# Macaron transformer layer: half-step expert FFN, causal grouped-query attention, half-step FFN

A Trainium2 kernel in Tile, and a series of changes to it. Each change is traced through the code, then its result is given.

The kernel keeps the four batches in `xs`, runs the first expert FFN densely for batches 0 and 1, and then walks 48 attention units in a static loop. Each unit makes four `place` calls, and each call advances every generator in `running` by one step, so routing, slot assignment, expert pairs and `combine` work are woven between projections, scores and value products. Grouped FFNs rank tokens by expert with matmuls over `group.above` and `group.both`, gather rows from DRAM by index, run one expert per 128-row tile and gather the results back. TensorE does matmuls and transposes, VectorE and ScalarE evacuate PSUM, Pool does elementwise sums and indirect transfers, and SP moves most other data. Dependences follow the order in which the code issues accesses, and tagged pools with fixed slot counts bound how many tiles live at once.

## The inputs

The reference program's inputs, by name, type and shape:

~~~text
L0_attn_x: float32 [4, 512, 256]
L0_attn_wq: float32 [2048, 256]
L0_attn_wk: float32 [512, 256]
L0_attn_wv: float32 [512, 256]
L0_attn_wo: float32 [256, 2048]
L0_attn_key_weights: float32 [16]
L0_ffn_router_w: float32 [256, 8]
L0_ffn_router_b: float32 [8]
L0_ffn_expert_w: float32 [8, 256, 256]
L0_ffn_expert_b: float32 [8, 256]
L0_ffn_proj_w: float32 [256, 256]
L0_ffn_proj_b: float32 [256]
L0_ffn_norm_w: float32 [256]
~~~

## The kernel

This version passes the check below.

~~~python
import math
from contextlib import ExitStack
import concourse.bass as bass
import concourse.tile as tile
from concourse import mybir
from concourse.masks import make_causal_mask, make_identity, make_upper_triangular
from concourse._compat import with_exitstack
F32 = mybir.dt.float32
I32 = mybir.dt.int32
AF = mybir.ActivationFunctionType
ALU = mybir.AluOpType
AX = mybir.AxisListType
P = 128
B = 4
S = 512
D = 256
H = 16
KV = 4
G = H // KV
HD = 128
E = 8
NC = D // P
NT = S // P
HALF = HD // 2
BL = 32
NB = P // BL
GB = 2
NK = GB * NT
SLOTS = 2 * NK + E - 1
PAIRS = (SLOTS + 1) // 2
EH = E // 2
LN_EPS = 1e-5
RMS_EPS = 1e-6
LOWEST = -3.0e38
@with_exitstack
def macaron_kernel(ctx: ExitStack, tc: tile.TileContext, x, wq, wk, wv, wo, key_weights, router_w, router_b,
                   expert_w, expert_b, proj_w, proj_b, norm_w, cos, sin, ramp, out):
    nc = tc.nc
    const = ctx.enter_context(tc.tile_pool(name="const", bufs=1))
    work = ctx.enter_context(tc.tile_pool(name="work", bufs=2))
    small = ctx.enter_context(tc.tile_pool(name="small", bufs=3))
    psum = ctx.enter_context(tc.tile_pool(name="psum", bufs=2, space=bass.MemoryType.PSUM))
    dram = ctx.enter_context(tc.tile_pool(name="dram", bufs=1, space=bass.MemoryType.DRAM))
    xs = [const.tile([P, NT, D], F32, tag=f"x{b}", name=f"x{b}") for b in range(B)]
    rw = const.tile([P, NC, E], F32, tag="rw", name="rw")
    rb = const.tile([P, E], F32, tag="rb", name="rb")
    rmp = const.tile([P, E], F32, tag="rmp", name="rmp")
    pw = const.tile([P, NC, D], F32, tag="pw", name="pw")
    pb = const.tile([P, D], F32, tag="pb", name="pb")
    nw = const.tile([P, D], F32, tag="nw", name="nw")
    wq_sb = const.tile([P, NC, H * HD], F32, tag="wq", name="wq_sb")
    wk_sb = const.tile([P, NC, KV * HD], F32, tag="wk", name="wk_sb")
    wv_sb = const.tile([P, NC, KV * HD], F32, tag="wv", name="wv_sb")
    wo_sb = const.tile([P, H, D], F32, tag="wo", name="wo_sb")
    kws = const.tile([P, H], F32, tag="kws", name="kws")
    cos_sb = const.tile([P, S], F32, tag="cos", name="cos_sb")
    sin_sb = const.tile([P, S], F32, tag="sin", name="sin_sb")
    def load_x(b):
        nc.sync.dma_start(xs[b], x[b * S : (b + 1) * S, :].rearrange("(t p) d -> p t d", p=P))
    load_x(0)
    nc.scalar.dma_start(rw, router_w.rearrange("(c p) e -> p c e", p=P))
    nc.scalar.dma_start(rb, router_b.partition_broadcast(P))
    nc.scalar.dma_start(rmp, ramp.partition_broadcast(P))
    def experts(who, bias_queue):
        ews = [work.tile([P, EH, NC, D], F32, tag="turned", name=f"ew_{who}_{i}") for i in range(2)]
        eb = work.tile([P, E, D], F32, tag="prT", name=f"eb_{who}")
        for j in range(4):
            for c in range(NC):
                e = 2 * j
                nc.sync.dma_start(
                    ews[e // EH][:, e % EH : e % EH + 2, c, :],
                    expert_w[e : e + 2, c * P : (c + 1) * P, :].rearrange("e p f -> p e f"),
                )
        bias_queue.dma_start(
            eb.rearrange("p e f -> p (e f)"), expert_b.rearrange("e f -> (e f)").partition_broadcast(P)
        )
        return ews, eb
    dense = {0: experts(0, nc.scalar)}
    nc.scalar.dma_start(pw, proj_w.rearrange("(c p) f -> p c f", p=P))
    nc.scalar.dma_start(pb, proj_b.partition_broadcast(P))
    nc.scalar.dma_start(nw, norm_w.partition_broadcast(P))
    for b in range(1, B):
        load_x(b)
    nc.sync.dma_start(wk_sb, wk.rearrange("(c p) n -> p c n", p=P))
    nc.sync.dma_start(wv_sb, wv.rearrange("(c p) n -> p c n", p=P))
    nc.sync.dma_start(cos_sb, cos)
    nc.sync.dma_start(sin_sb, sin)
    nc.sync.dma_start(kws, key_weights.partition_broadcast(P))
    nc.sync.dma_start(wq_sb, wq.rearrange("(c p) n -> p c n", p=P))
    nc.sync.dma_start(wo_sb, wo)
    wb = dram.tile([E, P, NC + 1, D], F32, tag="wb", name="wb")
    for i in range(2):
        nc.sync.dma_start(
            wb[i * EH : (i + 1) * EH, :, :NC, :].rearrange("e p c f -> p e (c f)"),
            dense[0][0][i].rearrange("p e c f -> p e (c f)"),
        )
    nc.sync.dma_start(wb[:, :, NC, :].rearrange("e p f -> p e f"), dense[0][1])
    ident = const.tile([P, P], F32, tag="ident", name="ident")
    make_identity(nc, ident)
    mask = const.tile([P, S], F32, tag="mask", name="mask")
    nc.gpsimd.memset(mask[:, : S - P], 0.0)
    make_causal_mask(nc, mask[:, S - P :], mask_val=LOWEST)
    mhalf = const.tile([P, NT], F32, tag="mhalf", name="mhalf")
    nc.gpsimd.memset(mhalf, -0.5)
    before = const.tile([P, P], F32, tag="before", name="before")
    make_upper_triangular(nc, before, val=1.0, diag=False)
    ones = const.tile([P, P], F32, tag="ones", name="ones")
    nc.gpsimd.memset(ones, 1.0)
    tri = const.tile([P, E, E], F32, tag="tri", name="tri")
    nc.gpsimd.memset(tri, 1.0)
    nc.gpsimd.affine_select(
        out=tri, in_=tri, compare_op=ALU.is_gt, fill=0.0, base=0, pattern=[[1, E], [-1, E]], channel_multiplier=0
    )
    count = const.tile([P, P], F32, tag="count", name="count")
    nc.gpsimd.iota(count, pattern=[[1, P]], base=0, channel_multiplier=0, allow_small_or_imprecise_dtypes=True)
    tens = const.tile([P, NK], F32, tag="tens", name="tens")
    nc.gpsimd.iota(tens, pattern=[[P, NK]], base=0, channel_multiplier=0, allow_small_or_imprecise_dtypes=True)
    token = const.tile([P, NK], F32, tag="token", name="token")
    nc.gpsimd.iota(token, pattern=[[P, NK]], base=0, channel_multiplier=1, allow_small_or_imprecise_dtypes=True)
    nc.gpsimd.tensor_scalar_mul(nw, nw, 0.5)
    nc.gpsimd.tensor_scalar_mul(kws, kws, 1.0 / math.sqrt(HD))
    def layernorm(b, xn, who):
        mv = small.tile([P, NT, 2], F32, tag="mv", name=f"mv_{who}")
        rstd = small.tile([P, NT], F32, tag="rstd", name=f"rstd_{who}")
        for t in range(NT):
            st = small.tile([P, nc.vector.BN_STATS_DIM], F32, tag="st", name=f"st_{who}_{t}")
            nc.vector.bn_stats(st, xs[b][:, t, :])
            nc.vector.bn_aggr(mv[:, t, :], st)
        nc.gpsimd.tensor_scalar_add(rstd, mv[:, :, 1], LN_EPS)
        nc.gpsimd.tensor_tensor(rstd, rstd, mhalf, ALU.pow)
        yield
        for t in range(NT):
            nc.vector.tensor_scalar(
                xn[:, t, :], xs[b][:, t, :], mv[:, t, 0:1], rstd[:, t : t + 1], ALU.subtract, ALU.mult
            )
        yield
    def transposed(xn, xnT, who):
        for c in range(NC):
            pt = psum.tile([P, S], F32, tag="pt", name=f"ptx_{who}_{c}")
            for t in range(NT):
                nc.tensor.transpose(pt[:, t * P : (t + 1) * P], xn[:, t, c * P : (c + 1) * P], ident)
            nc.scalar.copy(xnT[:, c, :], pt)
    def ffn_route(f, b, group=None):
        who = f"f{f}_{b}"
        k = NT * (b - group.first) if group else 0
        if group:
            xn = work.tile([P, NT, D], F32, tag="xf", name=f"xn_{who}", bufs=1)
            xnT = work.tile([P, NC, S], F32, tag="xfT", name=f"xnT_{who}", bufs=1)
        else:
            both = work.tile([P, 2, NT * D], F32, tag="v", name=f"xn_{who}")
            xn = both[:, 0, :].rearrange("p (t d) -> p t d", d=D)
            xnT = both[:, 1, :].rearrange("p (c s) -> p c s", s=S)
        yield from layernorm(b, xn, who)
        transposed(xn, xnT, who)
        if group:
            rows = slice(k * P, (k + NT) * P)
            nc.gpsimd.dma_start(group.xn[rows, :].rearrange("(t p) d -> p t d", p=P), xn)
        yield
        pl = psum.tile([P, NT, E], F32, tag="pj", name=f"pl_{who}")
        for t in range(NT):
            for c in range(NC):
                nc.tensor.matmul(
                    pl[:, t, :], xnT[:, c, t * P : (t + 1) * P], rw[:, c, :], start=(c == 0), stop=(c == NC - 1)
                )
        yield
        def st8(n):
            return small.tile([P, NT, E], F32, tag=n, name=f"{n}_{who}", bufs=1)
        def st1(n):
            return small.tile([P, NT], F32, tag=n, name=f"{n}_{who}", bufs=1)
        def wide(a):
            return a.unsqueeze(2).to_broadcast([P, NT, E])
        ramp_b = rmp.unsqueeze(1).to_broadcast([P, NT, E])
        def pick(values, n):
            top, last = st1(f"top{n}"), st1(f"last{n}")
            hit = group.hits[:, n - 1, k : k + NT, :] if group else st8(f"hit{n}")
            nc.vector.tensor_reduce(top, values, AX.X, ALU.max)
            nc.vector.tensor_tensor(hit, values, wide(top), ALU.is_equal)
            nc.vector.tensor_tensor(hit, hit, ramp_b, ALU.mult)
            nc.vector.tensor_reduce(last, hit, AX.X, ALU.max)
            nc.vector.tensor_tensor(hit, hit, wide(last), ALU.is_equal)
            return top, hit
        lg, rest = st8("lg"), st8("rest")
        nc.vector.tensor_tensor(lg, pl, rb.unsqueeze(1).to_broadcast([P, NT, E]), ALU.add)
        top1, hit1 = pick(lg, 1)
        nc.vector.scalar_tensor_tensor(rest, hit1, LOWEST, lg, ALU.mult, ALU.add)
        top2, hit2 = pick(rest, 2)
        e2, w1 = st1("e2"), st1("w1")
        nc.vector.tensor_tensor(e2, top2, top1, ALU.subtract)
        nc.scalar.activation(e2, e2, AF.Exp)
        for t in range(NT):
            nc.gpsimd.tensor_tensor(xn[:, t, :], xn[:, t, :], pb, ALU.add)
        yield
        nc.vector.tensor_scalar_add(w1, e2, 1.0)
        nc.vector.reciprocal(w1, w1)
        if group:
            nc.vector.tensor_scalar_mul(group.w[:, 0, k : k + NT], w1, 0.5)
            nc.vector.tensor_tensor(group.w[:, 1, k : k + NT], e2, group.w[:, 0, k : k + NT], ALU.mult)
            nc.vector.tensor_tensor(group.both[:, k : k + NT, :], hit1, hit2, ALU.add)
            for i in range(k, k + NT):
                nc.gpsimd.tensor_tensor(group.above[:, i + 1, :], group.above[:, i, :], group.both[:, i, :], ALU.add)
            nc.gpsimd.dma_start(group.res[rows, :].rearrange("(t p) d -> p t d", p=P), xn)
            return
        fw = st8("fw")
        nc.vector.tensor_tensor(e2, e2, w1, ALU.mult)
        nc.vector.tensor_tensor(hit1, hit1, wide(w1), ALU.mult)
        nc.vector.tensor_tensor(hit2, hit2, wide(e2), ALU.mult)
        nc.vector.tensor_tensor(fw, hit1, hit2, ALU.add)
        dense_routed[f, b] = xn, xnT, fw
    def ffn_experts(f, b, t, routed, weights):
        _, xnT, fw = routed
        ews, eb = weights
        who = f"f{f}_{b}_{t}"
        acc = work.tile([P, 2, D], F32, tag="ga", name=f"acc_{who}")[:, 0, :]
        for j in range(E // 2):
            ph = psum.tile([P, 2, D], F32, tag="sc", name=f"ph_{who}_{j}", bufs=3)
            i = 2 * j % EH
            for c in range(NC):
                nc.tensor.matmul(
                    ph, xnT[:, c, t * P : (t + 1) * P], ews[2 * j // EH][:, i : i + 2, c, :],
                    start=(c == 0), stop=(c == NC - 1),
                )
            h = work.tile([P, 2, D], F32, tag="h", name=f"h_{who}_{j}")
            nc.vector.tensor_tensor(h, ph, eb[:, 2 * j : 2 * j + 2, :], ALU.add)
            s = work.tile([P, 2, D], F32, tag="tb", name=f"s_{who}_{j}", bufs=3)
            nc.scalar.activation(s, h, AF.Silu)
            for i in range(2):
                e = 2 * j + i
                if e == 0:
                    nc.vector.tensor_scalar_mul(acc, s[:, i, :], fw[:, t, 0:1])
                else:
                    nc.vector.scalar_tensor_tensor(acc, s[:, i, :], fw[:, t, e : e + 1], acc, ALU.mult, ALU.add)
        return acc
    class Group:
        def __init__(self, f, first):
            self.f, self.first = f, first
            self.xn = dram.tile([NK * P, D], F32, tag=f"xn{f}", name=f"xn_dram{f}")
            self.res = dram.tile([NK * P, D], F32, tag=f"res{f}", name=f"res{f}")
            self.rows = dram.tile([SLOTS * P, D], F32, tag=f"rows{f}", name=f"rows{f}")
            def kept(shape, n, dtype=F32):
                return small.tile(shape, dtype, tag=n, name=f"{n}_{f}", bufs=1)
            self.hits = kept([P, 2, NK, E], "hits")
            self.both = kept([P, NK, E], "both")
            self.above = kept([P, NK + 1, E], "above")
            self.w = kept([P, 2, NK], "w")
            self.slot = kept([P, 2, NK], "slot", I32)
            self.source = kept([P, SLOTS], "source", I32)
            self.expert = kept([1, SLOTS], "expert", I32)
            nc.gpsimd.memset(self.above[:, 0, :], 0.0)
    def ffn_slots(g):
        f = g.f
        def tmp(shape, n, dtype=F32):
            return small.tile(shape, dtype, tag=n, name=f"{n}_{f}", bufs=1)
        def wide(shape, n):
            return work.tile(shape, F32, tag="pr", name=f"{n}_{f}", bufs=5)
        rank = psum.tile([P, NK + 1, E], F32, tag="pj", name=f"rank_{f}")
        nc.tensor.matmul(rank[:, :NK, :], ones, g.above[:, :NK, :], start=True, stop=False)
        nc.tensor.matmul(rank[:, :NK, :], before, g.both, start=False, stop=True)
        nc.tensor.matmul(rank[:, NK, :], ones, g.above[:, NK, :], start=True, stop=True)
        yield
        more = wide([P, E, NK], "more")
        nc.vector.tensor_tensor(
            more, rank[:, NK, :].unsqueeze(2).to_broadcast([P, E, NK]),
            tens.unsqueeze(1).to_broadcast([P, E, NK]), ALU.is_gt,
        )
        tiles, base = tmp([P, E], "tiles"), tmp([P, E], "base")
        nc.vector.tensor_reduce(tiles, more, AX.X, ALU.add)
        sums = wide([P, E, E], "lower")
        nc.vector.tensor_tensor(sums, tiles.unsqueeze(1).to_broadcast([P, E, E]), tri, ALU.mult)
        nc.vector.tensor_reduce(base, sums, AX.X, ALU.add)
        pos = wide([P, NK, E], "pos")
        nc.vector.scalar_tensor_tensor(
            pos, base.unsqueeze(1).to_broadcast([P, NK, E]), float(P), rank[:, :NK, :], ALU.mult, ALU.add
        )
        sel = wide([P, 2, NK, E], "sel")
        for i in range(2):
            nc.vector.tensor_tensor(sel[:, i], g.hits[:, i], pos, ALU.mult)
        slot = tmp([P, 2, NK], "slotf")
        nc.vector.tensor_reduce(slot, sel, AX.X, ALU.add)
        nc.vector.tensor_copy(g.slot, slot)
        yield
        upto = wide([P, SLOTS, E], "upto")[0:1]
        nc.vector.tensor_tensor(
            upto, base[0:1, :].unsqueeze(1).to_broadcast([1, SLOTS, E]),
            count[0:1, :SLOTS].unsqueeze(2).to_broadcast([1, SLOTS, E]), ALU.is_le,
        )
        number = tmp([P, SLOTS], "number")[0:1]
        nc.vector.tensor_reduce(number, upto, AX.X, ALU.add)
        nc.vector.tensor_scalar_add(g.expert, number, -1.0)
        tile_i, place_i = tmp([P, 2, NK], "tilei", I32), tmp([P, 2, NK], "placei", I32)
        nc.vector.tensor_single_scalar(tile_i, g.slot, 7, ALU.logical_shift_right)
        nc.vector.tensor_single_scalar(place_i, g.slot, P - 1, ALU.bitwise_and)
        tile_f, place_f = tmp([P, 2, NK], "tilef"), tmp([P, 2, NK], "placef")
        nc.vector.tensor_copy(tile_f, tile_i)
        nc.vector.tensor_copy(place_f, place_i)
        yield
        source = psum.tile([P, SLOTS], F32, tag="pt", name=f"source_{f}")
        for i in range(2):
            inn = work.tile([P, NK, SLOTS], F32, tag="h", name=f"inn_{f}_{i}")
            nc.vector.tensor_tensor(
                inn, count[:, :SLOTS].unsqueeze(1).to_broadcast([P, NK, SLOTS]),
                tile_f[:, i, :].unsqueeze(2).to_broadcast([P, NK, SLOTS]), ALU.is_equal,
            )
            nc.vector.tensor_tensor(inn, inn, token.unsqueeze(2).to_broadcast([P, NK, SLOTS]), ALU.mult)
            for j in range(GB):
                at = work.tile([P, NT, P], F32, tag="pr", name=f"at_{f}_{i}_{j}", bufs=5)
                nc.vector.tensor_tensor(
                    at, count.unsqueeze(1).to_broadcast([P, NT, P]),
                    place_f[:, i, j * NT : (j + 1) * NT].unsqueeze(2).to_broadcast([P, NT, P]), ALU.is_equal,
                )
                for t in range(NT):
                    k = j * NT + t
                    nc.tensor.matmul(
                        source, at[:, t, :], inn[:, k, :], start=(i == 0 and k == 0), stop=(i == 1 and k == NK - 1)
                    )
                yield
        nc.vector.tensor_copy(g.source, source)
    def slots_pair(g, p):
        n = min(2, SLOTS - 2 * p)
        who = f"{g.f}_{p}"
        wts = []
        xg = work.tile([P, 2, D], F32, tag="xg", name=f"xg_{who}")
        for m in range(n):
            i = 2 * p + m
            e = nc.sync.value_load(g.expert[0:1, i : i + 1], min_val=0, max_val=E - 1)
            wt = work.tile([P, 1, NC + 1, D], F32, tag="wt", name=f"wt_{who}_{m}", bufs=4)
            nc.sync.dma_start(wt, wb[bass.DynSlice(e, 1)].rearrange("e p c f -> p e c f"))
            wts.append(wt)
            nc.gpsimd.indirect_dma_start(
                xg[:, m, :], None, g.xn[:, :], bass.IndirectOffsetOnAxis(ap=g.source[:, i : i + 1], axis=0)
            )
        yield
        yield
        pt = psum.tile([P, 2, NC, P], F32, tag="pt", name=f"ptg_{who}")
        for m in range(n):
            for c in range(NC):
                nc.tensor.transpose(pt[:, m, c, :], xg[:, m, c * P : (c + 1) * P], ident)
        xT = work.tile([P, 2, NC, P], F32, tag="xT", name=f"xT_{who}", bufs=2)
        nc.scalar.copy(xT[:, :n], pt[:, :n])
        yield
        ph = psum.tile([P, 2, D], F32, tag="pt", name=f"phg_{who}")
        h = work.tile([P, 2, D], F32, tag="h", name=f"hg_{who}")
        for m in range(n):
            for c in range(NC):
                nc.tensor.matmul(ph[:, m, :], xT[:, m, c, :], wts[m][:, 0, c, :], start=(c == 0), stop=(c == NC - 1))
        for m in range(n):
            nc.vector.tensor_tensor(h[:, m, :], ph[:, m, :], wts[m][:, 0, NC, :], ALU.add)
        s = work.tile([P, 2, D], F32, tag="tb", name=f"sg_{who}", bufs=3)
        nc.scalar.activation(s[:, :n], h[:, :n], AF.Tanh, scale=0.5)
        yield
        nc.vector.scalar_tensor_tensor(h[:, :n], s[:, :n], 1.0, h[:, :n], ALU.add, ALU.mult)
        yield
        nc.sync.dma_start(g.rows[2 * p * P : (2 * p + n) * P, :].rearrange("(m p) d -> p m d", p=P), h[:, :n])
    def combine(g, k):
        who = f"{g.f}_{k}"
        ga = work.tile([P, 2, D], F32, tag="ga", name=f"ga_{who}")
        for i in range(2):
            nc.gpsimd.indirect_dma_start(
                ga[:, i, :], None, g.rows[:, :], bass.IndirectOffsetOnAxis(ap=g.slot[:, i, k : k + 1], axis=0)
            )
        yield
        yield
        yield
        acc = ga[:, 0, :]
        nc.vector.tensor_scalar_mul(acc, acc, g.w[:, 0, k : k + 1])
        nc.vector.scalar_tensor_tensor(acc, ga[:, 1, :], g.w[:, 1, k : k + 1], acc, ALU.mult, ALU.add)
        res = work.tile([P, D], F32, tag="res", name=f"res_{who}")
        nc.gpsimd.dma_start(res, g.res[k * P : (k + 1) * P, :])
        yield
        yield from ffn_finish(g.f, g.first + k // NT, k % NT, res, acc)
    def ffn_finish(f, b, t, y, acc):
        who = f"f{f}_{b}_{t}"
        pt = psum.tile([P, NC, P], F32, tag="pt", name=f"ptc_{who}")
        for c in range(NC):
            nc.tensor.transpose(pt[:, c, :], acc[:, c * P : (c + 1) * P], ident)
        accT = work.tile([P, NC, P], F32, tag="accT", name=f"accT_{who}", bufs=1)
        nc.scalar.copy(accT, pt)
        yield
        po = psum.tile([P, D], F32, tag="pj", name=f"po_{who}")
        for c in range(NC):
            nc.tensor.matmul(po, accT[:, c, :], pw[:, c, :], start=(c == 0), stop=(c == NC - 1))
        nc.vector.tensor_tensor(y, po, y, ALU.add)
        yield
        sq = work.tile([P, 2 * D], F32, tag="h", name=f"sq_{who}")[:, :D]
        ms = small.tile([P, 1], F32, tag="ms", name=f"ms_{who}")
        nc.scalar.activation(sq, y, AF.Square, accum_out=ms)
        nc.gpsimd.tensor_scalar(ms, ms, 1.0 / D, RMS_EPS, ALU.mult, ALU.add)
        nc.gpsimd.tensor_tensor(ms, ms, mhalf[:, 0:1], ALU.pow)
        yield
        nc.vector.scalar_tensor_tensor(y, y, ms, nw, ALU.mult, ALU.mult)
        nc.gpsimd.tensor_tensor(xs[b][:, t, :], xs[b][:, t, :], y, ALU.add)
        if f == 1:
            r = b * S + t * P
            queue = nc.gpsimd if b < GB else nc.sync
            queue.dma_start(out[r : r + P, :], xs[b][:, t, :])
    def rope(dst, ps, who, scale=None):
        tb = work.tile([P, S], F32, tag="tb", name=f"tb_{who}", bufs=3)
        lo, hi = slice(0, HALF), slice(HALF, HD)
        for o, i, table, t in ((slice(0, HD), slice(0, HD), cos_sb, dst), (lo, hi, sin_sb, tb), (hi, lo, sin_sb, tb)):
            if scale is None:
                nc.vector.tensor_tensor(t[o, :], ps[i, :], table[i, :], ALU.mult)
            else:
                nc.vector.scalar_tensor_tensor(t[o, :], ps[i, :], scale[i, :], table[i, :], ALU.mult, ALU.mult)
        nc.gpsimd.tensor_tensor(dst, dst, tb, ALU.add)
    def attn_prepare(b):
        who = f"a{b}"
        xn = work.tile([P, NT, D], F32, tag="xf", name=f"xn_{who}", bufs=1)
        yield from layernorm(b, xn, who)
        xnT = work.tile([P, NC, S], F32, tag="xnT", name=f"xnT_{who}")
        transposed(xn, xnT, who)
        yield
        v = work.tile([P, NT, KV * HD], F32, tag="v", name=f"v_{who}")
        for t in range(NT):
            pv = psum.tile([P, KV * HD], F32, tag="pj", name=f"pv_{who}_{t}")
            for c in range(NC):
                nc.tensor.matmul(
                    pv, xnT[:, c, t * P : (t + 1) * P], wv_sb[:, c, :], start=(c == 0), stop=(c == NC - 1)
                )
            nc.scalar.copy(v[:, t, :], pv)
            if t == 1:
                yield
        prep[b] = xnT, v
    def projected(xnT, w, h, who):
        ps = psum.tile([P, S], F32, tag="pj", name=f"pp_{who}")
        for c in range(NC):
            nc.tensor.matmul(
                ps, w[:, c, h * HD : (h + 1) * HD], xnT[:, c, :], start=(c == 0), stop=(c == NC - 1)
            )
        return ps
    def attn_k(b, kv, prep):
        kT = work.tile([P, S], F32, tag="kT", name=f"kT_{b}_{kv}")
        rope(kT, projected(prep[0], wk_sb, kv, f"k_{b}_{kv}"), f"k_{b}_{kv}")
        return kT
    def attn_q(b, h, prep):
        qT = work.tile([P, S], F32, tag="qT", name=f"qT_{b}_{h}", bufs=2 * G)
        rope(qT, projected(prep[0], wq_sb, h, f"q_{b}_{h}"), f"q_{b}_{h}", kws[:, h : h + 1])
        return qT
    def attn_scores(b, kv, ts, qs, kT):
        who = f"{b}_{kv}_{ts[0]}"
        run = sum(t + 1 for t in ts) * G * BL
        turned = work.tile([P, NB, NT * G * BL], F32, tag="turned", name=f"turned_{who}")
        first = 0
        for t in ts:
            n = (t + 1) * P
            nm = small.tile([P, G], F32, tag="nm", name=f"nm_{who}_{t}")
            sums = small.tile([P, G], F32, tag="sums", name=f"sums_{who}_{t}")
            place = turned[:, :, first * G * BL : (first + t + 1) * G * BL]
            prs = []
            for i in range(G):
                ps = psum.tile([P, S], F32, tag="sc", name=f"ps_{who}_{t}_{i}", bufs=3)
                nc.tensor.matmul(ps[:, :n], qs[i][:, t * P : n], kT[:, :n], start=True, stop=True)
                nc.vector.tensor_tensor_reduce(
                    out=ps[:, :n], in0=ps[:, :n], in1=mask[:, S - n :], scale=-1.0, scalar=-LOWEST,
                    op0=ALU.add, op1=ALU.min, accum_out=nm[:, i : i + 1],
                )
                pr = work.tile([P, S], F32, tag="pr", name=f"pr_{who}_{t}_{i}", bufs=5)
                nc.scalar.activation(
                    pr[:, :n], ps[:, :n], AF.Exp, bias=nm[:, i : i + 1], scale=-1.0, accum_out=sums[:, i : i + 1]
                )
                prs.append(pr)
            nc.vector.reciprocal(sums, sums)
            for i, pr in enumerate(prs):
                nc.scalar.mul(pr[:, :n], pr[:, :n], sums[:, i : i + 1])
                nc.vector.transpose(
                    place.rearrange("p c (j g q) -> p g j c q", g=G, q=BL)[:, i],
                    pr[:, :n].rearrange("p (j c k) -> p j c k", c=NB, k=BL),
                )
            first += t + 1
        prT = work.tile([P, NB, NT * G * BL], F32, tag="prT", name=f"prT_{who}")
        for a in range(NB):
            for c in range(NB):
                nc.sync.dma_start(
                    prT[c * BL : (c + 1) * BL, a, :run], turned[a * BL : (a + 1) * BL, c, :run]
                )
        return prT
    def attn_values(b, kv, ts, prT, v):
        oTs = []
        first = 0
        for t in ts:
            who = f"{b}_{kv}_{t}"
            po = psum.tile([P, G * P], F32, tag="po", name=f"pa_{who}", bufs=1)
            for j in range(t + 1):
                nc.tensor.matmul(
                    po.rearrange("p (a r) -> p a r", a=NB), v[:, j, kv * HD : (kv + 1) * HD],
                    prT[:, :, (first + j) * G * BL : (first + j + 1) * G * BL], start=(j == 0), stop=(j == t),
                )
            first += t + 1
            oT = work.tile([P, G, P], F32, tag="oT", name=f"oT_{who}")
            nc.scalar.copy(
                oT.rearrange("p g (a q) -> p g a q", a=NB), po.rearrange("p (a g q) -> p g a q", a=NB, g=G)
            )
            oTs.append((b, kv, t, oT))
        return oTs
    def attn_out(b, kv, t, oT):
        pw_ = psum.tile([P, D], F32, tag="pt", name=f"pw_{b}_{kv}_{t}")
        for i in range(G):
            nc.tensor.matmul(
                pw_, oT[:, i, :], wo_sb[:, kv * G + i, :], start=(i == 0), stop=(i == G - 1)
            )
        nc.vector.tensor_tensor(xs[b][:, t, :], pw_, xs[b][:, t, :], ALU.add)
    def at_once(steps):
        for _ in steps:
            pass
    def ffn_dense(f, b, weights, ahead=None):
        routed = dense_routed.pop((f, b))
        late = None
        for t in range(NT):
            acc = ffn_experts(f, b, t, routed, weights)
            if late is not None:
                at_once(ffn_finish(f, b, t - 1, routed[0][:, t - 1, :], late))
            late = acc
            if t == 1 and ahead is not None:
                at_once(ahead)
        at_once(ffn_finish(f, b, NT - 1, routed[0][:, NT - 1, :], late))
    PARTS = ((0, 1), (2,), (3,))
    NU = KV * len(PARTS)
    groups = [(b, kv) for b in range(B) for kv in range(KV)]
    units = [(g, ts) for g in range(len(groups)) for ts in PARTS]
    prep, kTs, qTs = {}, {}, {}
    def project(g, heads):
        if g >= len(groups):
            return
        b, kv = groups[g]
        for i in heads:
            if i == 0:
                kTs[g] = attn_k(b, kv, prep[b])
            qTs[g, i] = attn_q(b, kv * G + i, prep[b])
    prTs = {}
    def score(n):
        if n < len(units):
            g, ts = units[n]
            prTs[n] = attn_scores(*groups[g], ts, [qTs[g, i] for i in range(G)], kTs[g])
    dense_routed = {}
    at_once(ffn_route(0, 0))
    ffn_dense(0, 0, dense[0], ffn_route(0, 1))
    ffn_dense(0, 1, dense[0], attn_prepare(0))
    project(0, range(G))
    score(0)
    project(1, (0,))
    score(1)
    PLACES = 4
    begin = {}
    def at(place, steps):
        begin.setdefault(place, []).append(steps)
    def routed_ffn(f, first, routes, slots):
        def route(b):
            if f not in gs:
                gs[f] = Group(f, first)
            yield from ffn_route(f, b, gs[f])
        def later(steps, *args):
            yield from steps(gs[f], *args)
        for b, place in zip((first, first + 1), routes):
            at(place, route(b))
        at(slots, later(ffn_slots))
        place = slots + 8
        for p in range(PAIRS):
            at(place + 2 * p, later(slots_pair, p))
        place += 2 * PAIRS + 5
        for k in range(NK):
            at(place + 3 * k, later(combine, k))
    gs = {}
    L = PLACES * NU
    routed_ffn(0, 2, (0, 4), 10)
    routed_ffn(1, 0, (L + 20, 2 * L + 6), 2 * L + 14)
    for b in range(1, B):
        at(b * L - 24, attn_prepare(b))
    at(3 * L + 32, ffn_route(1, 2))
    running = []
    def place(i):
        running.extend(begin.get(i, ()))
        for steps in list(running):
            if next(steps, "done") == "done":
                running.remove(steps)
    waiting = []
    for n, (g, ts) in enumerate(units):
        b, kv = groups[g]
        place(PLACES * n)
        part = PARTS.index(ts)
        project(g + (2 if part == 2 else 1), ((1, 2), (3,), (0,))[part])
        place(PLACES * n + 1)
        score(n + 2)
        place(PLACES * n + 2)
        for w in waiting:
            attn_out(*w)
        place(PLACES * n + 3)
        waiting = attn_values(b, kv, ts, prTs.pop(n), prep[b][1])
    dense[1] = experts(1, nc.sync)
    for w in waiting:
        attn_out(*w)
    ffn_dense(1, B - 2, dense[1], ffn_route(1, B - 1))
    ffn_dense(1, B - 1, dense[1])
def kernel(**inputs):
    import numpy as np
    import concourse.bacc as bacc
    from concourse.bass_utils import run_bass_kernel_spmd
    def given(name):
        return np.asarray(inputs["L0_" + name])
    def rows(a):
        return np.ascontiguousarray(a.T)
    inv_freq = np.float32(1.0) / np.power(np.float32(10000.0), np.arange(HALF, dtype=np.float32) / np.float32(HALF))
    ang = inv_freq[:, None] * np.arange(S, dtype=np.float32)[None, :]
    cos, sin = np.cos(ang), np.sin(ang)
    arrays = {
        "x": np.ascontiguousarray(given("attn_x").reshape(B * S, D)),
        "wq": rows(given("attn_wq")),
        "wk": rows(given("attn_wk")),
        "wv": rows(given("attn_wv")),
        "wo": np.ascontiguousarray(given("attn_wo").T.reshape(H, HD, D).transpose(1, 0, 2)),
        "key_weights": given("attn_key_weights"),
        "router_w": given("ffn_router_w"),
        "router_b": given("ffn_router_b"),
        "expert_w": given("ffn_expert_w"),
        "expert_b": given("ffn_expert_b"),
        "proj_w": given("ffn_proj_w"),
        "proj_b": given("ffn_proj_b"),
        "norm_w": given("ffn_norm_w"),
        "cos": np.concatenate([cos, cos]).astype(np.float32),
        "sin": np.concatenate([sin, -sin]).astype(np.float32),
        "ramp": np.arange(E, 0, -1).astype(np.float32),
    }
    nc = bacc.Bacc("TRN2", target_bir_lowering=False, num_devices=1)
    args = [
        nc.dram_tensor(f"in_{name}_dram", a.shape, mybir.dt.from_np(a.dtype), kind="ExternalInput").ap()
        for name, a in arrays.items()
    ]
    out = nc.dram_tensor("out_0_dram", (B * S, D), F32, kind="ExternalOutput").ap()
    with tile.TileContext(nc) as tc:
        macaron_kernel(tc, *args, out)
    r = run_bass_kernel_spmd(nc, [{f"in_{name}_dram": a for name, a in arrays.items()}], core_ids=[0])
    return r.results[0]["out_0_dram"].reshape(B, S, D)
~~~

## The check

Each version is built for the chip and then run in the instruction-level simulator with its race detector on. The run must end, and the outputs must be finite and agree with the reference within bounds. A version can fail by a data race (a PSUM bank conflict among them), a semaphore race, a deadlock, NaN or inf, wrong values, a read of memory that it has not written, or a refusal by the build. The simulator fills memory that was never written with NaN and refuses most reads of bytes that still belong to an earlier tile. Tile gives a tile its slot at its first write; tiles of one tag take their slots in the order in which the code first writes them, while other ready work may be reordered; a deadlock over slots is found when the kernel is built.

## Change 1, to the kernel above

~~~diff
--- before.py
+++ after.py
@@ -535,7 +535,7 @@
     ffn_dense(0, 1, dense[0], attn_prepare(0))
     project(0, range(G))
     score(0)
-    project(1, (0,))
+    project(1, (0, 1))
     score(1)
     PLACES = 4
     begin = {}
@@ -562,7 +562,7 @@
     routed_ffn(0, 2, (0, 4), 10)
     routed_ffn(1, 0, (L + 20, 2 * L + 6), 2 * L + 14)
     for b in range(1, B):
-        at(b * L - 24, attn_prepare(b))
+        at(b * L - 28, attn_prepare(b))
     at(3 * L + 32, ffn_route(1, 2))
     running = []
     def place(i):
@@ -575,7 +575,7 @@
         b, kv = groups[g]
         place(PLACES * n)
         part = PARTS.index(ts)
-        project(g + (2 if part == 2 else 1), ((1, 2), (3,), (0,))[part])
+        project(g + (1 if part == 0 else 2), ((2, 3), (0,), (1,))[part])
         place(PLACES * n + 1)
         score(n + 2)
         place(PLACES * n + 2)
~~~

The change projects k and the q heads 0, 1 and 3 of later groups one unit earlier, and starts each in-loop `attn_prepare` four places earlier. Two things are to be checked: whether `prep[b]` is set before the first `project` call that reads it, and whether the single `xf` slot passes from the `xn` of `ffn_route(1, 0)` to that of `attn_prepare(2)` without a cycle of waits.

`L` is 48, and `attn_prepare(b)` starts at place 48b - 28. Its five steps are the statistics with `rstd`, the `xn` writes, the transposes, two `pv` tiles, and two more `pv` tiles with `prep[b] = xnT, v`, which therefore runs at 48b - 24. The loop's `project` reaches group 4b first as `g` plus 2 with `part` 1, at unit 12b - 5, after place 48b - 20. The assignment stands four places ahead of its first reader. The `kT` and `qT` slots that group `g + 2` takes from `part` 1 on last held group `g`, whose last score is issued earlier, at `part` 0.

`ffn_route(1, 0)` and `attn_prepare(2)` both start at 68, the route first in `running`. Both issue `xn` at 69, so the second waits for the slot. The route's remaining accesses are its transposes and `group.xn` transfer at 70, the `pb` additions at 72 and the `group.res` transfer at 73. Its `pt` tiles come before the other's in tag order, and the additions and transfers need only the route's own `xn` and `pb`. All of them are free to run while the second write waits, so no wait leads back to it.

Verdict: it passes the check.

Result: the version passed the check.

## Change 2, to the kernel above

~~~diff
--- before.py
+++ after.py
@@ -126,6 +126,7 @@
             st = small.tile([P, nc.vector.BN_STATS_DIM], F32, tag="st", name=f"st_{who}_{t}")
             nc.vector.bn_stats(st, xs[b][:, t, :])
             nc.vector.bn_aggr(mv[:, t, :], st)
+        yield
         nc.gpsimd.tensor_scalar_add(rstd, mv[:, :, 1], LN_EPS)
         nc.gpsimd.tensor_tensor(rstd, rstd, mhalf, ALU.pow)
         yield
@@ -196,6 +197,7 @@
             nc.vector.tensor_scalar_mul(group.w[:, 0, k : k + NT], w1, 0.5)
             nc.vector.tensor_tensor(group.w[:, 1, k : k + NT], e2, group.w[:, 0, k : k + NT], ALU.mult)
             nc.vector.tensor_tensor(group.both[:, k : k + NT, :], hit1, hit2, ALU.add)
+            yield
             for i in range(k, k + NT):
                 nc.gpsimd.tensor_tensor(group.above[:, i + 1, :], group.above[:, i, :], group.both[:, i, :], ALU.add)
             nc.gpsimd.dma_start(group.res[rows, :].rearrange("(t p) d -> p t d", p=P), xn)
@@ -383,6 +385,7 @@
         sq = work.tile([P, 2 * D], F32, tag="h", name=f"sq_{who}")[:, :D]
         ms = small.tile([P, 1], F32, tag="ms", name=f"ms_{who}")
         nc.scalar.activation(sq, y, AF.Square, accum_out=ms)
+        yield
         nc.gpsimd.tensor_scalar(ms, ms, 1.0 / D, RMS_EPS, ALU.mult, ALU.add)
         nc.gpsimd.tensor_tensor(ms, ms, mhalf[:, 0:1], ALU.pow)
         yield
@@ -562,7 +565,7 @@
     routed_ffn(0, 2, (0, 4), 10)
     routed_ffn(1, 0, (L + 20, 2 * L + 6), 2 * L + 14)
     for b in range(1, B):
-        at(b * L - 24, attn_prepare(b))
+        at(b * L - 28, attn_prepare(b))
     at(3 * L + 32, ffn_route(1, 2))
     running = []
     def place(i):
@@ -571,6 +574,7 @@
             if next(steps, "done") == "done":
                 running.remove(steps)
     waiting = []
+    ctx.enter_context(tc.manual_schedule(engines={mybir.EngineType.Pool}))
     for n, (g, ts) in enumerate(units):
         b, kv = groups[g]
         place(PLACES * n)
~~~

The change adds yields in `layernorm`, `ffn_route` and `ffn_finish`, starts in-loop `attn_prepare` four places earlier, and puts Pool under `tc.manual_schedule` from the main loop on. Two things are to be checked: whether the `xf` handover from `ffn_route` to `attn_prepare` forms no cycle with Pool's code order and the `pj` slots, and whether `group.above` is complete before the `rank` matmuls of `ffn_slots`.

`ffn_route(1, 0)` and `attn_prepare(2)` both start at place 68, the route first in `running`. Both issue `xn` at 70. At 72 the route issues `pl` and `attn_prepare(2)` its first two `pv` tiles, all in `pj`; then unit 18 calls `project` for group 7, heads 1 and 2, whose `ps` tiles follow in `pj` order. The route's `group.res` transfer comes at 75.

The one `xf` slot stays with the route's `xn` until that transfer. Pool keeps code order, so the transfer stands behind `nc.gpsimd.tensor_tensor(dst, dst, tb, ALU.add)` of those heads. That addition needs `ps`, whose first write follows the `pv` tiles. They need `xnT`, which is transposed from the `xn` of `attn_prepare(2)`, which waits for the `xf` slot. The circle is closed.

For `group.above`, batch 3's route starts at 4 and writes rows 5 to 8 at 11, while `ffn_slots` reads rows 0 to 8 at 10. That second fault needs a run, and the deadlock is found while building.

Verdict: it deadlocks.

Result: the version deadlocked.

~~~text
DeadlockException: Deadlock detected!
Tile xn_a2_3548 (needed by I-3651, InstTensorScalarPtr from kernel.py::134) is waiting for a slot of tag 'xf' of pool 'work' (bufs=1); all of that tag's slots are held by xn_f1_0_3532.
Tile oT_1_2_1_3861 (needed by I-3862, InstTensorCopy from kernel.py::491) is waiting for a slot of tag 'oT' of pool 'work' (bufs=2); all of that tag's slots are held by oT_1_1_3_3699, oT_1_2_0_3856.
Tile pa_1_2_2_3966 (needed by I-3967, InstMatmult from kernel.py::485) is waiting for a slot of tag 'po' of pool 'psum' (bufs=1); all of that tag's slots are held by pa_1_2_1_3858.
If the tiles on a line above must be live at the same time, raise bufs= for their tag or give some of them another tag.
  line 630, in kernel: with tile.TileContext(nc) as tc:
~~~

## Change 3, to the kernel above

~~~diff
--- before.py
+++ after.py
@@ -196,6 +196,7 @@
             nc.vector.tensor_scalar_mul(group.w[:, 0, k : k + NT], w1, 0.5)
             nc.vector.tensor_tensor(group.w[:, 1, k : k + NT], e2, group.w[:, 0, k : k + NT], ALU.mult)
             nc.vector.tensor_tensor(group.both[:, k : k + NT, :], hit1, hit2, ALU.add)
+            yield
             for i in range(k, k + NT):
                 nc.gpsimd.tensor_tensor(group.above[:, i + 1, :], group.above[:, i, :], group.both[:, i, :], ALU.add)
             nc.gpsimd.dma_start(group.res[rows, :].rearrange("(t p) d -> p t d", p=P), xn)
@@ -383,6 +384,7 @@
         sq = work.tile([P, 2 * D], F32, tag="h", name=f"sq_{who}")[:, :D]
         ms = small.tile([P, 1], F32, tag="ms", name=f"ms_{who}")
         nc.scalar.activation(sq, y, AF.Square, accum_out=ms)
+        yield
         nc.gpsimd.tensor_scalar(ms, ms, 1.0 / D, RMS_EPS, ALU.mult, ALU.add)
         nc.gpsimd.tensor_tensor(ms, ms, mhalf[:, 0:1], ALU.pow)
         yield
@@ -562,7 +564,7 @@
     routed_ffn(0, 2, (0, 4), 10)
     routed_ffn(1, 0, (L + 20, 2 * L + 6), 2 * L + 14)
     for b in range(1, B):
-        at(b * L - 24, attn_prepare(b))
+        at(b * L - 26, attn_prepare(b))
     at(3 * L + 32, ffn_route(1, 2))
     running = []
     def place(i):
@@ -571,6 +573,7 @@
             if next(steps, "done") == "done":
                 running.remove(steps)
     waiting = []
+    ctx.enter_context(tc.manual_schedule(engines={mybir.EngineType.Pool}))
     for n, (g, ts) in enumerate(units):
         b, kv = groups[g]
         place(PLACES * n)
~~~

The change adds yields before the `group.above` sums and after the Square in `ffn_finish`, starts in-loop `attn_prepare` two places earlier, and puts Pool under `tc.manual_schedule` from the main loop on. Two things are to be checked: whether `group.above` is fully written before the `rank` matmuls of `ffn_slots` read it, and whether the `xf` handover to `attn_prepare` forms no cycle with Pool's code order.

A grouped route now does its statistics and `rstd` at s, `xn` at s+1, the transposes at s+2, `pl` at s+3, the picks at s+4, `group.both` at s+5 and the sums at s+6. In the first group the routes start at 0 and 4, so rows 1 to 4 of `group.above` are written at 6 and rows 5 to 8 at 10. `ffn_slots` joins `running` at 10, behind the older route, so the sums are issued before the `rank` matmuls. In the second group the last sums come at 108, before 110.

`ffn_route(1, 0)` writes `xn` at 69 and issues the `group.res` transfer at 74. `attn_prepare(2)` starts at 70, issues `xn` at 71 and its first `pv` tiles at 73. Pool's order ahead of the transfer holds the `rope` additions of unit 18, after place 72, whose `pj` tiles precede those `pv` tiles. The `combine` with `k` equal to 7 reaches its Pool `ms` work only at 75. The transfer waits on nothing that needs the `xn` of `attn_prepare(2)`, so the slot is released.

Verdict: it passes the check.

Result: the version passed the check.
